# Software-pipelined softmax and denominator stages, key loads a full round ahead, and a contiguous target load in the raw-Bass target-attention kernel

A Trainium2 kernel in raw Bass, reviewed for correctness before it was run.

## The reference

~~~python
import numpy as np
import jax
import jax.numpy as jnp
def _softmax(x, axis=-1):
    return jax.nn.softmax(x, axis=axis)
def _gelu(x):
    return jax.nn.gelu(x, approximate=True)
def _silu(x):
    return jax.nn.silu(x)
def _sigmoid(x):
    return jax.nn.sigmoid(x)
def _layernorm(x, axis=-1, eps=1e-05):
    m = jnp.mean(x, axis=axis, keepdims=True)
    v = jnp.var(x, axis=axis, keepdims=True)
    return (x - m) / jnp.sqrt(v + eps)
def _scatter_add(tgt, idx, src, axis=0):
    return tgt.at[idx].add(src)
def _segment_sum(src, seg, n):
    return jax.ops.segment_sum(src, seg, n)
kernel_name = 'mk_rec_standalone_d1_rec_r8_9b2f77'
def setup_inputs(seed: int=0):
    np.random.seed(seed)
    _w = jnp.asarray
    def _rec_inputs():
        import jax
        import jax.numpy as jnp
        _rk = jax.random.key(seed)
        r_target_key = -0.00154741 + 1.00114 * jax.random.normal(jax.random.fold_in(_rk, 1), (2048, 64), jnp.float32)
        r_item_keys = -0.00010897 + 0.999902 * jax.random.normal(jax.random.fold_in(_rk, 2), (2048, 200, 64), jnp.float32)
        r_item_values = 0.000157846 + 1.00013 * jax.random.normal(jax.random.fold_in(_rk, 3), (2048, 200, 64), jnp.float32)
        r_mask = jax.random.randint(jax.random.fold_in(_rk, 4), (2048, 200), 0, 2, jnp.int32)
        return (r_target_key, r_item_keys, r_item_values, r_mask)
    r_target_key, r_item_keys, r_item_values, r_mask = _rec_inputs()
    def _L0_rec_setup():
        import jax, jax.numpy as jnp
        import numpy as np
        B, L, D = (512, 200, 64)
        key = jax.random.key(seed)
        ks = jax.random.split(key, 7)
        target_key = jax.random.normal(ks[0], (B, D), dtype=jnp.float32)
        item_keys = jax.random.normal(ks[1], (B, L, D), dtype=jnp.float32)
        item_values = jax.random.normal(ks[2], (B, L, D), dtype=jnp.float32)
        mask = jax.random.randint(ks[3], (B, L), 0, 2, dtype=jnp.int32)
        scale = 1.0 / np.sqrt(D)
        W_target = jax.random.uniform(ks[4], (D, D), jnp.float32, -scale, scale)
        W_item = jax.random.uniform(ks[5], (D, D), jnp.float32, -scale, scale)
        W_value = jax.random.uniform(ks[6], (D, D), jnp.float32, -scale, scale)
        return {'target_key': target_key, 'item_keys': item_keys, 'item_values': item_values, 'mask': mask, 'W_target': W_target, 'W_item': W_item, 'W_value': W_value}
    _L0_rec_all = _L0_rec_setup()
    _L0_rec_in = {k: v for k, v in _L0_rec_all.items() if k in ('W_target', 'W_item', 'W_value')}
    del _L0_rec_all
    return {'r_target_key': r_target_key, 'r_item_keys': r_item_keys, 'r_item_values': r_item_values, 'r_mask': r_mask, 'L0_rec_W_target': _L0_rec_in['W_target'], 'L0_rec_W_item': _L0_rec_in['W_item'], 'L0_rec_W_value': _L0_rec_in['W_value']}
def reference(r_target_key, r_item_keys, r_item_values, r_mask, L0_rec_W_target, L0_rec_W_item, L0_rec_W_value):
    import jax
    import jax.numpy as jnp
    def _L0_rec_ref(target_key, item_keys, item_values, mask, W_target, W_item, W_value):
        import jax, jax.numpy as jnp
        import numpy as np
        B, L, D = (512, 200, 64)
        scaler = jnp.float32(D) ** 0.5
        q = target_key @ W_target.T
        k = jnp.einsum('bld,ed->ble', item_keys, W_item)
        v = jnp.einsum('bld,ed->ble', item_values, W_value)
        scores = jnp.einsum('bd,bld->bl', q, k) / scaler
        scores = scores + -100000000.0 * (1.0 - mask.astype(scores.dtype))
        w = jax.nn.softmax(scores, axis=1)
        return jnp.einsum('bl,bld->bd', w, v)
    y = _L0_rec_ref(r_target_key, r_item_keys, r_item_values, r_mask, L0_rec_W_target, L0_rec_W_item, L0_rec_W_value)
    return y
_drawn_inputs = setup_inputs
def setup_inputs(seed=0):
    import zlib
    import numpy as np
    out = dict(_drawn_inputs(seed))
    spreads = {}
    factors = {}
    for name, (base, spread) in spreads.items():
        noise = np.random.default_rng([zlib.crc32(name.encode()), seed]).standard_normal(out[name].shape)
        drawn = base * np.exp(spread * noise) if base else spread * noise
        out[name] = jnp.asarray(drawn.astype(out[name].dtype))
    for name, factor in factors.items():
        out[name] = (out[name] * factor).astype(out[name].dtype)
    return out
~~~

## The kernel before

This version passed the check below.

~~~python
import concourse.bass as bass
from concourse import mybir
from contextlib import ExitStack
def target_attention(nc, target, keys, values, mask, w_target, w_item, w_value, out):
    fp32 = mybir.dt.float32
    int32 = mybir.dt.int32
    ALU = mybir.AluOpType
    ACT = mybir.ActivationFunctionType
    AX = mybir.AxisListType
    B, L, D = keys.shape
    P = 128
    PARTS = 8
    TB = P // PARTS
    LI = L // PARTS
    ROW = LI * D
    HT, ST, RT = 2, 4, 8
    HALVES = RT // HT
    ROUNDS = B // (TB * RT)
    J = 5
    GROUPS = LI // J
    JM, JD = J * TB, J * D
    SQ = 32
    SCALE = float(D) ** -0.5
    MASKED = 100000000.0
    assert LI % J == 0 and JM <= P and JD <= 512 and ROUNDS * RT * TB == B
    keys_v = keys.rearrange("b (o i) d -> (b o) (i d)", o=PARTS).rearrange(
        "(c t p) x -> c p t x", p=P, t=HT)
    values_v = values.rearrange("b (o i) d -> (b o) (i d)", o=PARTS).rearrange(
        "(c t p) x -> c p t x", p=P, t=HT)
    mask_v = mask.rearrange("b (o i) -> (b o) i", o=PARTS).rearrange("(r t p) i -> r p t i", p=P, t=RT)
    target_v = target.rearrange("(r b) d -> b r d", b=P)
    out_v = out.rearrange("(r b) d -> r b d", b=P)
    ctx = ExitStack()
    with ctx:
        def sb(name, shape, dt=fp32):
            return ctx.enter_context(nc.sbuf_tensor(name, shape, dt))
        def ps(name):
            return ctx.enter_context(nc.psum_tensor(name, [P, 512], fp32))
        def sem(name):
            return ctx.enter_context(nc.semaphore(name))
        key_sb = [sb(f"key{j}", [P, HT, LI, D]) for j in range(HALVES)]
        value_sb = [sb(f"value{j}", [P, HT, LI * D]) for j in range(HALVES)]
        mask_raw = sb("mask_raw", [P, RT, LI], int32)
        mask_bias = sb("mask_bias", [P, 2, ST * LI])
        dots = sb("dots", [P, 2, ST * LI])
        scores = sb("scores", [P, 2, ST, LI])
        peak = sb("peak", [P, 2, SQ])
        peak_t = sb("peak_t", [P, 2, SQ])
        batch_peak = sb("batch_peak", [P, 2, SQ // PARTS])
        shift = sb("shift", [P, 2, SQ])
        weights = sb("weights", [P, 2, ST, LI])
        weight_sum = sb("weight_sum", [P, 2, ST])
        spread = sb("spread", [P, 2, ST, LI, TB])
        recip = sb("recip", [JM, 2, ST])
        crossed = sb("crossed", [JM, 2, JD])
        mixed = sb("mixed", [D, P])
        out_sb = sb("out_sb", [P, D])
        target_sb = sb("target_sb", [P, ROUNDS, D])
        target_t = sb("target_t", [D, ROUNDS * P])
        target_rep = sb("target_rep", [D, P, PARTS])
        wt_sb = sb("wt_sb", [D, D])
        wi_sb = sb("wi_sb", [D, D])
        wv_sb = sb("wv_sb", [D, D])
        w_query = sb("w_query", [D, D])
        wv_t = sb("wv_t", [D, D])
        ident = sb("ident", [P, P])
        own = sb("own", [P, TB])
        own_rep = sb("own_rep", [P, J, TB])
        query = [ps("query0"), ps("query1")]
        cross = [ps("cross0"), ps("cross1")]
        mixed_ps, denom_ps, out_ps = ps("mixed_ps"), ps("denom_ps"), ps("out_ps")
        keys_in = [sem(f"keys_in{j}") for j in range(HALVES)]
        values_in = [sem(f"values_in{j}") for j in range(HALVES)]
        mask_in, weights_in, target_in, target_rest_in = (
            sem("mask_in"), sem("weights_in"), sem("target_in"), sem("target_rest_in"))
        ident_zero, ident_ready = sem("ident_zero"), sem("ident_ready")
        own_ready, own_rep_ready, peak_clear = sem("own_ready"), sem("own_rep_ready"), sem("peak_clear")
        folded, turned_wv, turned_target = sem("folded"), sem("turned_wv"), sem("turned_target")
        folded_copied, wv_copied, target_copied = (
            sem("folded_copied"), sem("wv_copied"), sem("target_copied"))
        target_spread = sem("target_spread")
        query_ready = sem("query_ready")
        multiplied, summed = sem("multiplied"), sem("summed")
        bias_ready, masked, peaked, turned, grouped, shift_ready = (
            sem("bias_ready"), sem("masked"), sem("peaked"), sem("turned"), sem("grouped"),
            sem("shift_ready"))
        exps_ready = sem("exps_ready")
        spread_ready = sem("spread_ready")
        denom_ready, recip_ready = sem("denom_ready"), sem("recip_ready")
        cross_ready, cross_copied, picked = sem("cross_ready"), sem("cross_copied"), sem("picked")
        mixed_copied, out_ready, out_copied, out_stored = (
            sem("mixed_copied"), sem("out_ready"), sem("out_copied"), sem("out_stored"))
        block = ctx.enter_context(nc.Block())
        def rounds(engine, body):
            body(0, first=True, last=False)
            with engine.Fori(1, ROUNDS - 1) as r:
                body(r, first=False, last=False)
            body(ROUNDS - 1, first=False, last=True)
        @block.sync
        def _(sp):
            def load_keys(r, j, first):
                if not first:
                    sp.wait_ge(summed, HALVES * (r - 1) + j + 1)
                sp.dma_start(key_sb[j][:, :, :, :].rearrange("p t i d -> p t (i d)"),
                             keys_v[HALVES * r + j]).then_inc(keys_in[j], 16)
            def load_mask(r, first):
                if not first:
                    sp.wait_ge(bias_ready, 2 * r)
                sp.dma_start(mask_raw[:, :, :], mask_v[r]).then_inc(mask_in, 16)
            def body(r, first, last):
                for j in range(HALVES):
                    if j < HALVES - 2:
                        load_keys(r, j + 2, first)
                    elif not last:
                        load_keys(r + 1, j + 2 - HALVES, False)
                    if not first:
                        sp.wait_ge(cross_ready, RT * (r - 1) + HT * (j + 1))
                    sp.dma_start(value_sb[j][:, :, :], values_v[HALVES * r + j]).then_inc(values_in[j], 16)
                    if j == 1 and not last:
                        load_mask(r + 1, False)
            load_keys(0, 0, True)
            load_mask(0, True)
            load_keys(0, 1, True)
            sp.dma_start(target_sb[:, ROUNDS // 4:, :], target_v[:, ROUNDS // 4:, :]).then_inc(target_rest_in, 16)
            rounds(sp, body)
        @block.gpsimd
        def _(pool):
            nc.gpsimd.memset(ident[:, :], 0.0).then_inc(ident_zero, 1)
            pool.wait_ge(ident_zero, 1)
            nc.gpsimd.affine_select(out=ident[:, :], in_=ident[:, :], compare_op=ALU.not_equal, fill=1.0,
                                    base=0, pattern=[[-1, P]], channel_multiplier=1).then_inc(ident_ready, 1)
            def body(r, first, last):
                for k in range(2):
                    for h in range(2):
                        pool.wait_ge(exps_ready, RT * r + ST * k + HT * (h + 1))
                        if not first:
                            pool.wait_ge(cross_ready, RT * (r - 1) + ST * k + HT * (h + 1))
                        t0 = HT * h
                        w = weights[:, k, t0:t0 + HT, :].rearrange("p t i -> p (t i)")
                        nc.gpsimd.tensor_tensor(
                            spread[:, k, t0:t0 + HT, :, :].rearrange("p t i m -> p (t i) m"),
                            w.unsqueeze(2).to_broadcast([P, HT * LI, TB]),
                            own[:, :].unsqueeze(1).to_broadcast([P, HT * LI, TB]),
                            ALU.mult).then_inc(spread_ready, 1)
            pool.wait_ge(own_ready, 1)
            rounds(pool, body)
        @block.vector
        def _(dve):
            nc.vector.memset(peak[:, :, :], 0.0).then_inc(peak_clear, 1)
            dve.wait_ge(ident_ready, 1)
            nc.vector.tensor_reduce(out=own[:, :], in_=ident[:, :].rearrange("p (m o) -> p m o", o=PARTS),
                                    axis=AX.X, op=ALU.add).then_inc(own_ready, 1)
            dve.wait_ge(own_ready, 1)
            nc.vector.tensor_copy(own_rep[:, :, :],
                                  own[:, :].unsqueeze(1).to_broadcast([P, J, TB])).then_inc(own_rep_ready, 1)
            dve.wait_ge(peak_clear, 1)
            def invert(r, k, first):
                dve.wait_ge(denom_ready, 2 * r + k + 1)
                if not first:
                    dve.wait_ge(cross_copied, RT * (r - 1) + ST * (k + 1))
                nc.vector.reciprocal(recip[:, k, :], denom_ps[0:JM, ST * k:ST * (k + 1)]).then_inc(recip_ready, 1)
            def body(r, first, last):
                for k in range(2):
                    step = 2 * r + k
                    for h in range(2):
                        j = 2 * k + h
                        half = HALVES * r + j
                        dve.wait_ge(keys_in[j], 16 * (r + 1))
                        if h == 0:
                            dve.wait_ge(query_ready, step + 1)
                        q = query[k][:, h * HT * D:(h + 1) * HT * D].rearrange("p (t d) -> p t d", t=HT)
                        nc.vector.tensor_tensor(key_sb[j][:, :, :, :], key_sb[j][:, :, :, :],
                                                q.unsqueeze(2).to_broadcast([P, HT, LI, D]),
                                                ALU.mult).then_inc(multiplied, 1)
                        dve.wait_ge(multiplied, half + 1)
                        nc.vector.tensor_reduce(out=dots[:, k, h * HT * LI:(h + 1) * HT * LI],
                                                in_=key_sb[j][:, :, :, :].rearrange("p t i d -> p (t i) d"),
                                                axis=AX.X, op=ALU.add).then_inc(summed, 1)
                        if h == 0 and k == 1:
                            invert(r, 0, first)
                        elif h == 0 and not first:
                            invert(r - 1, 1, False) if not isinstance(r, int) or r > 1 else invert(r - 1, 1, True)
                    dve.wait_ge(summed, HALVES * r + 2 * k + 2)
                    dve.wait_ge(bias_ready, step + 1)
                    if not first:
                        dve.wait_ge(exps_ready, RT * (r - 1) + ST * (k + 1))
                    nc.vector.scalar_tensor_tensor(
                        out=scores[:, k, :, :].rearrange("p t i -> p (t i)"), in0=dots[:, k, :], scalar=SCALE,
                        in1=mask_bias[:, k, :], op0=ALU.mult, op1=ALU.add).then_inc(masked, 1)
                    dve.wait_ge(masked, step + 1)
                    nc.vector.tensor_reduce(out=peak[:, k, 0:ST], in_=scores[:, k, :, :],
                                            axis=AX.X, op=ALU.max).then_inc(peaked, 1)
                    dve.wait_ge(peaked, step + 1)
                    nc.vector.transpose(peak_t[:, k, :], peak[:, k, :]).then_inc(turned, 1)
                    dve.wait_ge(turned, step + 1)
                    nc.vector.tensor_reduce(out=batch_peak[:, k, :],
                                            in_=peak_t[:, k, :].rearrange("p (m o) -> p m o", o=PARTS),
                                            axis=AX.X, op=ALU.max, negate=True).then_inc(grouped, 1)
                    dve.wait_ge(grouped, step + 1)
                    nc.vector.transpose(shift[:, k, :],
                                        batch_peak[:, k, :].unsqueeze(2).to_broadcast([P, SQ // PARTS, PARTS])
                                        ).then_inc(shift_ready, 1)
            rounds(dve, body)
            invert(ROUNDS - 1, 1, False)
        @block.scalar
        def _(act):
            act.dma_start(wt_sb[:, :], w_target).then_inc(weights_in, 16)
            act.dma_start(wi_sb[:, :], w_item).then_inc(weights_in, 16)
            act.dma_start(wv_sb[:, :], w_value).then_inc(weights_in, 16)
            act.dma_start(target_sb[:, 0:ROUNDS // 4, :], target_v[:, 0:ROUNDS // 4, :]).then_inc(target_in, 16)
            act.wait_ge(folded, 1)
            nc.scalar.copy(w_query[:, :], denom_ps[0:D, 0:D]).then_inc(folded_copied, 1)
            def copy_target(n):
                act.wait_ge(turned_target, n + 1)
                nc.scalar.copy(target_t[:, n * 512:(n + 1) * 512], cross[n % 2][0:D, :]).then_inc(target_copied, 1)
            def spread_target(r, cols, first):
                if not first:
                    act.wait_ge(query_ready, 2 * r)
                nc.scalar.copy(target_rep[:, :, :],
                               cols.unsqueeze(2).to_broadcast([D, P, PARTS])).then_inc(target_spread, 1)
            def convert_mask(r, k, first):
                if k == 0:
                    act.wait_ge(mask_in, 16 * (r + 1))
                if not first:
                    act.wait_ge(masked, 2 * r + k - 1)
                nc.scalar.activation(mask_bias[:, k, :],
                                     mask_raw[:, ST * k:ST * (k + 1), :].rearrange("p t i -> p (t i)"),
                                     ACT.Copy, bias=-MASKED, scale=MASKED).then_inc(bias_ready, 1)
            convert_mask(0, 0, True)
            convert_mask(0, 1, True)
            copy_target(0)
            act.wait_ge(target_copied, 1)
            spread_target(0, target_t[:, 0:P], True)
            for n in range(1, ROUNDS // 4):
                copy_target(n)
            act.wait_ge(turned_wv, 1)
            nc.scalar.copy(wv_t[:, :], out_ps[0:D, 0:D]).then_inc(wv_copied, 1)
            act.wait_ge(target_copied, ROUNDS // 4)
            def body(r, first, last):
                if not last:
                    spread_target(r + 1, target_t[:, bass.ds((r + 1) * P, P)], False)
                for k in range(2):
                    step = 2 * r + k
                    act.wait_ge(shift_ready, step + 1)
                    if not first:
                        act.wait_ge(spread_ready, HALVES * (r - 1) + 2 * (k + 1))
                        act.wait_ge(denom_ready, 2 * (r - 1) + k + 1)
                    for t in range(ST):
                        nc.scalar.activation(weights[:, k, t, :], scores[:, k, t, :], ACT.Exp,
                                             bias=shift[:, k, t:t + 1], scale=1.0,
                                             accum_out=weight_sum[:, k, t:t + 1]).then_inc(exps_ready, 1)
                    if not last:
                        convert_mask(r + 1, k, False)
                    for t in range(ST):
                        tile = RT * r + ST * k + t
                        act.wait_ge(cross_ready, tile + 1)
                        if t == 0:
                            act.wait_ge(recip_ready, step + 1)
                        if not (first and k == 0 and t < 2):
                            act.wait_ge(picked, tile - 1)
                        nc.scalar.mul(crossed[:, t % 2, :], cross[t % 2][0:JM, 0:JD],
                                      recip[:, k, t:t + 1]).then_inc(cross_copied, 1)
                act.wait_ge(picked, RT * (r + 1))
                if not first:
                    act.wait_ge(out_ready, r)
                nc.scalar.copy(mixed[:, :], mixed_ps[0:D, 0:P]).then_inc(mixed_copied, 1)
                act.wait_ge(out_ready, r + 1)
                if not first:
                    act.wait_ge(out_stored, 16 * r)
                nc.scalar.copy(out_sb[:, :], out_ps[:, 0:D]).then_inc(out_copied, 1)
                act.wait_ge(out_copied, r + 1)
                act.dma_start(out_v[r], out_sb[:, :]).then_inc(out_stored, 16)
            rounds(act, body)
            act.wait_ge(out_stored, 16 * ROUNDS)
        @block.tensor
        def _(pe):
            def make_query(r, k, first):
                if k == 0:
                    pe.wait_ge(target_spread, r + 1)
                if not first:
                    pe.wait_ge(multiplied, HALVES * (r - 1) + 2 * (k + 1))
                for t in range(ST):
                    b0 = (ST * k + t) * TB
                    last = nc.tensor.matmul(query[k][:, t * D:(t + 1) * D],
                                            target_rep[:, b0:b0 + TB, :].rearrange("d b o -> d (b o)"),
                                            w_query[:, :], start=True, stop=True)
                last.then_inc(query_ready, 1)
            def turn_target(n):
                if n >= 2:
                    pe.wait_ge(target_copied, n - 1)
                for x in range(4):
                    last = nc.tensor.transpose(cross[n % 2][0:D, x * P:(x + 1) * P],
                                               target_sb[:, 4 * n + x, :], ident[:, :])
                last.then_inc(turned_target, 1)
            pe.wait_ge(ident_ready, 1)
            pe.wait_ge(weights_in, 48)
            nc.tensor.matmul(denom_ps[0:D, 0:D], wt_sb[:, :], wi_sb[:, :], start=True, stop=True).then_inc(folded, 1)
            nc.tensor.transpose(out_ps[0:D, 0:D], wv_sb[:, :], ident[0:D, 0:D]).then_inc(turned_wv, 1)
            pe.wait_ge(target_in, 16)
            turn_target(0)
            pe.wait_ge(folded_copied, 1)
            make_query(0, 0, True)
            make_query(0, 1, True)
            pe.wait_ge(target_rest_in, 16)
            for n in range(1, ROUNDS // 4):
                turn_target(n)
            pe.wait_ge(target_copied, ROUNDS // 4)
            pe.wait_ge(wv_copied, 1)
            pe.wait_ge(own_rep_ready, 1)
            def cross_products(r, k, t, first):
                tile = RT * r + ST * k + t
                j, h = 2 * k + t // HT, t // HT
                if t % HT == 0:
                    pe.wait_ge(spread_ready, HALVES * r + j + 1)
                    pe.wait_ge(values_in[j], 16 * (r + 1))
                if not (first and k == 0 and t < 2):
                    pe.wait_ge(cross_copied, tile - 1)
                for g in range(GROUPS):
                    last = nc.tensor.matmul(
                        cross[t % 2][0:JM, 0:JD],
                        spread[:, k, t, g * J:(g + 1) * J, :].rearrange("p i m -> p (i m)"),
                        value_sb[j][:, t % HT, g * JD:(g + 1) * JD], start=(g == 0), stop=(g == GROUPS - 1))
                last.then_inc(cross_ready, 1)
            def pick(r, k, t, first):
                tile = RT * r + ST * k + t
                pe.wait_ge(cross_copied, tile + 1)
                if k == 0 and t == 0 and not first:
                    pe.wait_ge(mixed_copied, r)
                b0 = (ST * k + t) * TB
                for x in range(J):
                    last = nc.tensor.matmul(mixed_ps[0:D, b0:b0 + TB], crossed[:, t % 2, x * D:(x + 1) * D],
                                            ident[0:JM, x * TB:(x + 1) * TB], start=(x == 0), stop=(x == J - 1))
                last.then_inc(picked, 1)
            def body(r, first, last):
                for k in range(2):
                    if not last:
                        make_query(r + 1, k, False)
                    pe.wait_ge(exps_ready, RT * r + ST * (k + 1))
                    if not (first and k == 0):
                        pe.wait_ge(recip_ready, 2 * r + k)
                    nc.tensor.matmul(denom_ps[0:JM, ST * k:ST * (k + 1)],
                                     own_rep[:, :, :].rearrange("p j m -> p (j m)"),
                                     weight_sum[:, k, :], start=True, stop=True).then_inc(denom_ready, 1)
                    for t in range(ST):
                        cross_products(r, k, t, first)
                        if t > 0:
                            pick(r, k, t - 1, first)
                    pick(r, k, ST - 1, first)
                pe.wait_ge(mixed_copied, r + 1)
                if not first:
                    pe.wait_ge(out_copied, r)
                nc.tensor.matmul(out_ps[:, 0:D], mixed[:, :], wv_t[:, :], start=True, stop=True).then_inc(out_ready, 1)
            rounds(pe, body)
_INS = ["r_target_key", "r_item_keys", "r_item_values", "r_mask",
        "L0_rec_W_target", "L0_rec_W_item", "L0_rec_W_value"]
def kernel(**inputs):
    import numpy as np
    import concourse.bacc as bacc
    from concourse.bass_utils import run_bass_kernel_spmd
    nc = bacc.Bacc("TRN2", target_bir_lowering=False, num_devices=1)
    arrays, args = {}, []
    for name in _INS:
        a = np.ascontiguousarray(inputs[name])
        arrays[f"in_{name}"] = a
        args.append(nc.dram_tensor(f"in_{name}", a.shape, mybir.dt.from_np(a.dtype), kind="ExternalInput").ap())
    out = nc.dram_tensor("out", inputs["r_target_key"].shape, mybir.dt.float32, kind="ExternalOutput").ap()
    target_attention(nc, *args, out)
    r = run_bass_kernel_spmd(nc, [arrays], core_ids=[0])
    return r.results[0]["out"]
~~~

## The change

The change runs the exponentials and the softmax denominators one half-round ahead of the cross products that use them, so that ScalarE and TensorE have work while VectorE finishes the next scores. Key loads go out a full round ahead, into each key buffer as soon as its sum is done. The target rows are loaded in contiguous runs per partition, 4 rows for the head and 12 for the rest, and the copy out of PSUM undoes the row interleave. The reciprocal moves behind both key halves and drops a wait that the new order is meant to imply.

~~~diff
--- before.py
+++ after.py
@@ -27,9 +27,12 @@
         "(c t p) x -> c p t x", p=P, t=HT)
     values_v = values.rearrange("b (o i) d -> (b o) (i d)", o=PARTS).rearrange(
         "(c t p) x -> c p t x", p=P, t=HT)
     mask_v = mask.rearrange("b (o i) -> (b o) i", o=PARTS).rearrange("(r t p) i -> r p t i", p=P, t=RT)
-    target_v = target.rearrange("(r b) d -> b r d", b=P)
+    HEAD = 4
+    REST = ROUNDS - HEAD
+    target_head = target[0:P * HEAD, :].rearrange("(p x) d -> p x d", x=HEAD)
+    target_rest = target[P * HEAD:, :].rearrange("(p x) d -> p x d", x=REST)
     out_v = out.rearrange("(r b) d -> r b d", b=P)
     ctx = ExitStack()
     with ctx:
         def sb(name, shape, dt=fp32):
@@ -108,21 +111,22 @@
                     sp.wait_ge(bias_ready, 2 * r)
                 sp.dma_start(mask_raw[:, :, :], mask_v[r]).then_inc(mask_in, 16)
             def body(r, first, last):
                 for j in range(HALVES):
-                    if j < HALVES - 2:
-                        load_keys(r, j + 2, first)
-                    elif not last:
-                        load_keys(r + 1, j + 2 - HALVES, False)
+                    if not last:
+                        load_keys(r + 1, j, False)
                     if not first:
                         sp.wait_ge(cross_ready, RT * (r - 1) + HT * (j + 1))
                     sp.dma_start(value_sb[j][:, :, :], values_v[HALVES * r + j]).then_inc(values_in[j], 16)
                     if j == 1 and not last:
                         load_mask(r + 1, False)
+            sp.dma_start(target_sb[:, 0:HEAD, :], target_head).then_inc(target_in, 16)
             load_keys(0, 0, True)
+            load_keys(0, 1, True)
             load_mask(0, True)
-            load_keys(0, 1, True)
-            sp.dma_start(target_sb[:, ROUNDS // 4:, :], target_v[:, ROUNDS // 4:, :]).then_inc(target_rest_in, 16)
+            sp.dma_start(target_sb[:, HEAD:, :], target_rest).then_inc(target_rest_in, 16)
+            load_keys(0, 2, True)
+            load_keys(0, 3, True)
             rounds(sp, body)
         @block.gpsimd
         def _(pool):
             nc.gpsimd.memset(ident[:, :], 0.0).then_inc(ident_zero, 1)
@@ -153,12 +157,10 @@
             dve.wait_ge(own_ready, 1)
             nc.vector.tensor_copy(own_rep[:, :, :],
                                   own[:, :].unsqueeze(1).to_broadcast([P, J, TB])).then_inc(own_rep_ready, 1)
             dve.wait_ge(peak_clear, 1)
-            def invert(r, k, first):
+            def invert(r, k):
                 dve.wait_ge(denom_ready, 2 * r + k + 1)
-                if not first:
-                    dve.wait_ge(cross_copied, RT * (r - 1) + ST * (k + 1))
                 nc.vector.reciprocal(recip[:, k, :], denom_ps[0:JM, ST * k:ST * (k + 1)]).then_inc(recip_ready, 1)
             def body(r, first, last):
                 for k in range(2):
                     step = 2 * r + k
@@ -175,12 +177,12 @@
                         dve.wait_ge(multiplied, half + 1)
                         nc.vector.tensor_reduce(out=dots[:, k, h * HT * LI:(h + 1) * HT * LI],
                                                 in_=key_sb[j][:, :, :, :].rearrange("p t i d -> p (t i) d"),
                                                 axis=AX.X, op=ALU.add).then_inc(summed, 1)
-                        if h == 0 and k == 1:
-                            invert(r, 0, first)
-                        elif h == 0 and not first:
-                            invert(r - 1, 1, False) if not isinstance(r, int) or r > 1 else invert(r - 1, 1, True)
+                    if k == 1:
+                        invert(r, 0)
+                    elif not first:
+                        invert(r - 1, 1)
                     dve.wait_ge(summed, HALVES * r + 2 * k + 2)
                     dve.wait_ge(bias_ready, step + 1)
                     if not first:
                         dve.wait_ge(exps_ready, RT * (r - 1) + ST * (k + 1))
@@ -200,20 +202,23 @@
                     nc.vector.transpose(shift[:, k, :],
                                         batch_peak[:, k, :].unsqueeze(2).to_broadcast([P, SQ // PARTS, PARTS])
                                         ).then_inc(shift_ready, 1)
             rounds(dve, body)
-            invert(ROUNDS - 1, 1, False)
+            invert(ROUNDS - 1, 1)
         @block.scalar
         def _(act):
             act.dma_start(wt_sb[:, :], w_target).then_inc(weights_in, 16)
             act.dma_start(wi_sb[:, :], w_item).then_inc(weights_in, 16)
             act.dma_start(wv_sb[:, :], w_value).then_inc(weights_in, 16)
-            act.dma_start(target_sb[:, 0:ROUNDS // 4, :], target_v[:, 0:ROUNDS // 4, :]).then_inc(target_in, 16)
             act.wait_ge(folded, 1)
             nc.scalar.copy(w_query[:, :], denom_ps[0:D, 0:D]).then_inc(folded_copied, 1)
             def copy_target(n):
                 act.wait_ge(turned_target, n + 1)
-                nc.scalar.copy(target_t[:, n * 512:(n + 1) * 512], cross[n % 2][0:D, :]).then_inc(target_copied, 1)
+                if n == 0:
+                    rows = target_t[:, 0:P * HEAD].rearrange("d (p x) -> d x p", x=HEAD)
+                else:
+                    rows = target_t[:, P * HEAD:].rearrange("d (p x) -> d x p", x=REST)[:, HEAD * (n - 1):HEAD * n, :]
+                nc.scalar.copy(rows, cross[n % 2][0:D, :].rearrange("d (x p) -> d x p", x=HEAD)).then_inc(target_copied, 1)
             def spread_target(r, cols, first):
                 if not first:
                     act.wait_ge(query_ready, 2 * r)
                 nc.scalar.copy(target_rep[:, :, :],
@@ -230,33 +235,38 @@
             convert_mask(0, 1, True)
             copy_target(0)
             act.wait_ge(target_copied, 1)
             spread_target(0, target_t[:, 0:P], True)
-            for n in range(1, ROUNDS // 4):
+            for n in range(1, ROUNDS // HEAD):
                 copy_target(n)
             act.wait_ge(turned_wv, 1)
             nc.scalar.copy(wv_t[:, :], out_ps[0:D, 0:D]).then_inc(wv_copied, 1)
-            act.wait_ge(target_copied, ROUNDS // 4)
+            act.wait_ge(target_copied, ROUNDS // HEAD)
+            def exps(r, k, first):
+                act.wait_ge(shift_ready, 2 * r + k + 1)
+                if not first:
+                    act.wait_ge(spread_ready, HALVES * (r - 1) + 2 * (k + 1))
+                    act.wait_ge(denom_ready, 2 * (r - 1) + k + 1)
+                for t in range(ST):
+                    nc.scalar.activation(weights[:, k, t, :], scores[:, k, t, :], ACT.Exp,
+                                         bias=shift[:, k, t:t + 1], scale=1.0,
+                                         accum_out=weight_sum[:, k, t:t + 1]).then_inc(exps_ready, 1)
+            exps(0, 0, True)
             def body(r, first, last):
                 if not last:
                     spread_target(r + 1, target_t[:, bass.ds((r + 1) * P, P)], False)
                 for k in range(2):
-                    step = 2 * r + k
-                    act.wait_ge(shift_ready, step + 1)
-                    if not first:
-                        act.wait_ge(spread_ready, HALVES * (r - 1) + 2 * (k + 1))
-                        act.wait_ge(denom_ready, 2 * (r - 1) + k + 1)
-                    for t in range(ST):
-                        nc.scalar.activation(weights[:, k, t, :], scores[:, k, t, :], ACT.Exp,
-                                             bias=shift[:, k, t:t + 1], scale=1.0,
-                                             accum_out=weight_sum[:, k, t:t + 1]).then_inc(exps_ready, 1)
                     if not last:
                         convert_mask(r + 1, k, False)
+                    if k == 0:
+                        exps(r, 1, first)
+                    elif not last:
+                        exps(r + 1, 0, False)
                     for t in range(ST):
                         tile = RT * r + ST * k + t
                         act.wait_ge(cross_ready, tile + 1)
                         if t == 0:
-                            act.wait_ge(recip_ready, step + 1)
+                            act.wait_ge(recip_ready, 2 * r + k + 1)
                         if not (first and k == 0 and t < 2):
                             act.wait_ge(picked, tile - 1)
                         nc.scalar.mul(crossed[:, t % 2, :], cross[t % 2][0:JM, 0:JD],
                                       recip[:, k, t:t + 1]).then_inc(cross_copied, 1)
@@ -287,11 +297,11 @@
                 last.then_inc(query_ready, 1)
             def turn_target(n):
                 if n >= 2:
                     pe.wait_ge(target_copied, n - 1)
-                for x in range(4):
+                for x in range(HEAD):
                     last = nc.tensor.transpose(cross[n % 2][0:D, x * P:(x + 1) * P],
-                                               target_sb[:, 4 * n + x, :], ident[:, :])
+                                               target_sb[:, HEAD * n + x, :], ident[:, :])
                 last.then_inc(turned_target, 1)
             pe.wait_ge(ident_ready, 1)
             pe.wait_ge(weights_in, 48)
             nc.tensor.matmul(denom_ps[0:D, 0:D], wt_sb[:, :], wi_sb[:, :], start=True, stop=True).then_inc(folded, 1)
@@ -301,11 +311,11 @@
             pe.wait_ge(folded_copied, 1)
             make_query(0, 0, True)
             make_query(0, 1, True)
             pe.wait_ge(target_rest_in, 16)
-            for n in range(1, ROUNDS // 4):
+            for n in range(1, ROUNDS // HEAD):
                 turn_target(n)
-            pe.wait_ge(target_copied, ROUNDS // 4)
+            pe.wait_ge(target_copied, ROUNDS // HEAD)
             pe.wait_ge(wv_copied, 1)
             pe.wait_ge(own_rep_ready, 1)
             def cross_products(r, k, t, first):
                 tile = RT * r + ST * k + t
@@ -330,18 +340,24 @@
                 for x in range(J):
                     last = nc.tensor.matmul(mixed_ps[0:D, b0:b0 + TB], crossed[:, t % 2, x * D:(x + 1) * D],
                                             ident[0:JM, x * TB:(x + 1) * TB], start=(x == 0), stop=(x == J - 1))
                 last.then_inc(picked, 1)
+            def denominators(r, k, first):
+                pe.wait_ge(exps_ready, RT * r + ST * (k + 1))
+                if not (first and k == 0):
+                    pe.wait_ge(recip_ready, 2 * r + k)
+                nc.tensor.matmul(denom_ps[0:JM, ST * k:ST * (k + 1)],
+                                 own_rep[:, :, :].rearrange("p j m -> p (j m)"),
+                                 weight_sum[:, k, :], start=True, stop=True).then_inc(denom_ready, 1)
+            denominators(0, 0, True)
             def body(r, first, last):
                 for k in range(2):
                     if not last:
                         make_query(r + 1, k, False)
-                    pe.wait_ge(exps_ready, RT * r + ST * (k + 1))
-                    if not (first and k == 0):
-                        pe.wait_ge(recip_ready, 2 * r + k)
-                    nc.tensor.matmul(denom_ps[0:JM, ST * k:ST * (k + 1)],
-                                     own_rep[:, :, :].rearrange("p j m -> p (j m)"),
-                                     weight_sum[:, k, :], start=True, stop=True).then_inc(denom_ready, 1)
+                    if k == 0:
+                        denominators(r, 1, first)
+                    elif not last:
+                        denominators(r + 1, 0, False)
                     for t in range(ST):
                         cross_products(r, k, t, first)
                         if t > 0:
                             pick(r, k, t - 1, first)
~~~

## The check

The check is the build for the chip, then a run in the instruction-level simulator with its race detector on. The run must end, and the outputs must be finite and agree with the reference within bounds. The ways it can end:

A. it passes
B. a data race: two accesses to the same memory (SBUF, PSUM or DRAM) that nothing orders, a PSUM bank conflict among them
C. a semaphore race: a wait that different increments can meet, or an increment or clear that is not ordered with a wait and can change what the wait sees
D. deadlock or hang: instructions wait on each other for ever, whether the build finds the cycle, the simulator stops, or the run times out
E. NaN or inf turns up in an output or on the way
F. wrong values: finite, but they differ from the reference by more than the check allows
G. a read of memory that was never written or still holds another tile's data, or an access out of bounds
H. the build refuses the kernel: no space, an operand or instruction that the hardware rules do not allow, or a check of the builder such as low-precision accumulation
I. the chip stops the program with an error

## The review, before the run

The constants are ROUNDS=16, RT=8, ST=4, HALVES=4, HEAD=4 and REST=12.

**Reciprocal buffer (highest risk).** `invert` no longer waits on `cross_copied`, yet it overwrites `recip[:, k, :]`, which the ScalarE muls of round r-1 read.
- For k=0, `invert(r, 0)` waits `denom_ready >= 2r+1`. That matmul is issued in TensorE's `body(r-1)`, k=1.
- In program order it follows `pick(r-1, 0, 3)`, which waited `cross_copied >= 8(r-1)+4`.
- For k=1, `denominators(r, 1)` sits in `body(r)` after `pick(r-1, 1, 3)`, which waited `cross_copied >= 8r`.
- The dropped wait is therefore implied by semaphores TensorE already waits on, not by timing.

**`denom_ps` bank.** `denominators(r, k)` waits `recip_ready >= 2r+k`, so every earlier VectorE read is done. `denominators(0, 1, True)` still waits for 1, because its own k is 1. The total is 1 + 15·2 + 1 = 32 increments, and the trailing `invert(ROUNDS - 1, 1)` waits for 32.

**Exponentials ahead.** The order is (0,0), (0,1), (1,0), (1,1) and so on, so the `exps_ready` counts keep their meaning.
- `exps(r+1, 0)` waits `spread_ready >= 4r+2`, so GpSimd has read `weights[:, 0]`.
- It also waits `denom_ready >= 2r+1`, so `weight_sum[:, 0]` has been consumed.
- VectorE rewrites `scores` and `shift` only after `exps_ready >= 8(r-1)+4(k+1)`.

**Deadlock.**
- `exps(r+1, 0)` in ScalarE `body(r)` needs VectorE `body(r+1)`, k=0.
- That needs keys (r+1, 0..1), issued at `summed >= 4r+2`. It needs query (r+1, 0), made before `denominators(r, 1)`.
- It needs `bias_ready >= 2r+3`, from `convert_mask(r+1, 0)` earlier in ScalarE `body(r)`. It needs `denom_ready >= 2r+2`, from TensorE k=0.
- None of these depends on the cross products of (r, 1).
- `convert_mask(r+1, 0)` precedes `exps(r, 1)`. Its mask load needs `summed >= 4r+2`, `cross_ready >= 8(r-1)+4` and `bias_ready >= 2r+2`, all from earlier work.
- Value loads now sit behind a `summed` wait in the SP stream, but no sum depends on values of the same round.
- Before the loops, `exps(0, 0)` needs keys 0 and 1, query 0 and the first bias. `denominators(0, 0)` follows it.
- In the last round no keys, masks or exponentials of a next round are issued. The final muls take `recip_ready >= 32`.

**Key and value buffers.** `load_keys(r+1, j)` waits `summed >= 4r+j+1`, exactly the reduce of that buffer. VectorE has by then waited `keys_in[j] >= 16(r+1)`, so one semaphore never has two loads in flight. The highest key index is 4·15+3 = 63 of 64. Value loads keep their `cross_ready` guard.

**Target layout.**
- Head: `target_sb[p, x]` holds row 4p+x. The transpose puts it at `cross[0][:, 128x+p]`, and the copy writes column 4p+x.
- Rest: slot 4n+x holds row 512+12p+4(n-1)+x, and the copy writes that same column.
- Both copy operands are [64, 4, 128]. The three rest copies fill residues 0–3, 4–7 and 8–11 modulo 12, so all 1536 columns are written.
- `spread_target(0, ...)` reads only columns 0–127, from the head. Later rounds follow `target_copied >= 4`.

**Other PSUM banks.** `query[k]` is rewritten after `multiplied >= 4r+2(k+1)`. `cross[t % 2]` waits `cross_copied >= tile-1`, and `mixed_ps` and `out_ps` keep their guards. The accumulation groups are unchanged.

**Mask.** `convert_mask(r+1, k)` waits `masked >= 2r+k+1`, exactly the reader of that slot.

**Build and numerics.** No allocation grew, the stepped fp32 SBUF output is element-aligned, and the arithmetic and its order are the same.

The least trusted place is the stepped write of the three rest copies. They interleave in one address range, and no wait orders one of them behind the copy just before it. They share no byte, so only a coarse range test on same-engine writes could object.

A 0.90, B 0.04, C 0.01, D 0.02, E 0.005, F 0.01, G 0.005, H 0.01, I 0.00

Forecast: A.

## The result

The version passed the check.

## Which parts matter

Each of these was run through the same check:

- the change without its part at lines 305 to 343 (from `for n in range(1, ROUNDS // 4):`) of the kernel before: passed the check

## Why

The riskiest removal is the wait `dve.wait_ge(cross_copied, RT * (r - 1) + ST * (k + 1))` in `invert`. It kept VectorE from overwriting `recip[:, k, :]` while ScalarE's muls of round r-1 still read it. In the new code the order comes through TensorE.

- For k=0, `denominators(r, 0)` stands in `body(r-1)` under k=1. That is after `pick(r-1, 0, 3)`, whose `pe.wait_ge(cross_copied, tile + 1)` is 8(r-1)+4.
- For k=1, `denominators(r, 1)` stands in `body(r)` under k=0. That is after `pick(r-1, 1, 3)`, which waited for 8r.
- `invert` waits on the `denom_ready` increment of that same matmul, so every mul that read the old slot is done.

Had `denominators(r, 0)` stood ahead of the k=0 tiles of round r-1, that pick would no longer come before it. With ScalarE's order as printed the kernel would deadlock there, because `exps(r, 0)` stands behind the muls of those tiles (not run).

`denom_ps` is one bank shared by both values of k. `pe.wait_ge(recip_ready, 2 * r + k)` makes writes and reads alternate, so TensorE never writes columns of one k while VectorE reads the other. The matmuls number 1 + 15·2 + 1 = 32, which meets the last wait in `invert(ROUNDS - 1, 1)`.

`exps(r + 1, 0, False)` reuses `weights[:, 0]` and `weight_sum[:, 0]` before the k=1 tiles of round r. Its waits become `spread_ready >= 4r+2` and `denom_ready >= 2r+1`, which are GpSimd's and TensorE's reads of those slots in round r. The muls of (r, 0), which stand before it in ScalarE, order both reads as well: they wait `cross_ready` up to 8r+4, whose matmuls waited `spread_ready >= 4r+2`, and `recip_ready >= 2r+1`, whose `invert` waited `denom_ready >= 2r+1`.

There is no cycle. `exps(r+1, 0)` waits for VectorE's k=0 half of round r+1. Besides the exponentials of (r, 0), which stand earlier in ScalarE's stream, that half needs:

- its keys, loaded after `summed >= 4r+1` and `4r+2`;
- the query made before `denominators(r, 1)`;
- `bias_ready >= 2r+3`, from `convert_mask(r + 1, 0, False)`, which comes earlier in ScalarE's own stream;
- `denom_ready >= 2r+2`, from TensorE's k=0 trip.

The k=1 muls of round r stand after `exps(r+1, 0)` in ScalarE, and nothing in that list waits for them. Issuing `denominators(r, 1)` after the k=1 cross products of round r would close a loop: `exps(r+1, 0)` would wait, through `invert(r, 1)`, for muls standing behind it (not run).

Keys: `load_keys(r + 1, j, False)` waits `summed >= 4r+j+1`, the reduce of that very buffer. VectorE passed `keys_in[j] >= 16(r+1)` before that reduce, so two loads never share the semaphore in flight.

Target: slot x of partition p holds row 4p+x for the head and 512+12p+(slot-4) for the rest. `"d (p x) -> d x p"` on the destination undoes exactly that. A contiguous destination, as in the earlier copy, would have permuted the queries and given finite wrong values (not run).

The run with lines 305 to 343 left as before kept TensorE's old denominator order under the new ScalarE and VectorE order, and it passed. There `denominators` for (r, k) come just before that half's cross products, so the `recip` argument holds with more margin. The TensorE look-ahead is therefore not needed for the pass. The run does not test the target layout, the key schedule or the exponential look-ahead separately, and nothing shown says whether the change is faster.

## On a chip

The ScalarE skill page "ScalarE: Activation LUTs" reports measured `exp` errors of up to 165 ULP and advises measuring. Nothing shown says how the simulator evaluates `Exp`, and whether the look-ahead and the contiguous target load save time is not shown either.

## The review in hindsight

The forecast was right. The deciding step was following the dropped `cross_copied` wait through TensorE: "The dropped wait is therefore implied by semaphores TensorE already waits on, not by timing." It placed each `denominators` call in its real trip and gave the values 8(r-1)+4 and 8r, which match the code.

The deadlock step also held, because it listed what the early `exps(r+1, 0)` needs and found nothing behind it in ScalarE's stream. The least trusted place, the three interleaved copies into `target_t`, was rightly judged disjoint: residues 0–3, 4–7 and 8–11 modulo 12. The race detector raised no objection.

No real flaw shows. The review did not ask whether the order of `recip` depends on TensorE's look-ahead. The run with the old TensorE order answers that it does not.

## What to carry to other kernels

When a change drops a wait as implied, find the instruction whose increment the remaining wait needs, place it in its engine's stream, and read off which waits stand before it there. When a stage is moved ahead of another in one engine, list everything the moved stage waits for, through the other engines too, and check that none of it depends on work that stands behind the stage in the same stream. When a load changes which row lands in which partition, carry one row index through the load, the transpose and the copy.
